# A change to a kernel

A Trainium2 kernel in raw Bass. Each change is traced through the code before it is run; then its result is given, and at the end why.

## The inputs

The reference program's inputs, by name, type and shape:

~~~text
x: float32 [50000, 256]
src: int32 [25000]
dst: int32 [25000]
edge_attr_64: float32 [25000, 64]
L0_gnn_W: float32 [256, 256]
L0_gnn_b: float32 [256]
L1_gnn_W: float32 [256, 256]
L1_gnn_A: float32 [1, 576]
~~~

## The kernel

This version passes the check below. Parts that the changes do not touch are left out, as marked.

~~~python
from contextlib import ExitStack
import numpy as np
import concourse.bass as bass
from concourse import mybir
F32 = mybir.dt.float32
BF16 = mybir.dt.bfloat16
I32 = mybir.dt.int32
ALU = mybir.AluOpType
ACT = mybir.ActivationFunctionType
P = 128
N, D, E, DE = 50000, 256, 25000, 64
HALVES = D // P
GT = 7
TILES = 196
GROUPS = TILES // GT
GE = GT * P
EPAD = TILES * P
HT = TILES // 2
# ... lines 19 to 23 left out
ALPHA = 0.2
BIG = 1e37
PAD_DST = 65535
FAR = 65536
# ... lines 28 to 45 stand in the diff
        return blocks[g][:, half * HB * D:(half + 1) * HB * D]
    def is_group(g):
        return not isinstance(g, int) or 0 <= g < GROUPS
    def wait(engine, semaphore, count):
        if not isinstance(count, int) or count > 0:
            engine.wait_ge(semaphore, count)
    def every_group(engine, turn, apart=2):
        for g in (0, 1):
            turn(g, g, 0)
        with engine.Fori(1, (GROUPS - apart) // 2) as i:
            for s in range(2):
                turn(2 * i + s, s, i)
        for g in range(GROUPS - apart, GROUPS):
            turn(g, g % 2, g // 2)
    ctx = ExitStack()
    with ctx:
        def sb(name, shape, dt=F32):
            return ctx.enter_context(nc.sbuf_tensor(name, shape, dt))
        def ps(name, shape, dt=F32):
            return ctx.enter_context(nc.psum_tensor(name, shape, dt))
        def sem(name):
            return ctx.enter_context(nc.semaphore(name))
        def pair(name):
            return [sem(f"{name}{s}") for s in range(2)]
        w0_sb = sb("w0_sb", [P, HALVES, D])
        b0_all = sb("b0_all", [P, D])
        relu_b0 = sb("relu_b0", [P, D])
        u_src = sb("u_src", [P, D])
        u_dst = sb("u_dst", [P, D])
        u_sum = sb("u_sum", [P, 1])
# ... lines 76 to 87 stand in the diff
        match_l = sb("match_l", [P, TILES])
        code_l = sb("code_l", [P, TILES])
        dst_score = sb("dst_score", [P, TILES])
        logit_l = sb("logit_l", [P, TILES])
        weight_l = sb("weight_l", [P, TILES])
        per_total = sb("per_total", [P, TILES])
        src_rows_sb = sb("src_rows_sb", [P, 2, GT, D])
        dst_rows_sb = sb("dst_rows_sb", [P, 2, GT, D])
        dst_line_sb = sb("dst_line_sb", [P, 2, GE], I32)
        src_line_sb = sb("src_line_sb", [HT, 2, GE], I32)
        same = sb("same", [P, 2, GE])
        carries = sb("carries", [P, 2, GE])
        below = sb("below", [HT, 2, 2, GE], BF16)
        sums_t = sb("sums_t", [P, 2, D])
        proj = sb("proj", [P, 2 * GT, D])
        carried = sb("carried", [P, 2, D])
        scrap = sb("scrap", [P, GT, D], BF16)
        idx_now = sb("idx_now", [P, 2, 2, GT], I32)
# ... lines 106 to 112 left out
        e_rstd = sb("e_rstd", [P, GT])
        e_bias = sb("e_bias", [P, GT])
        e_dot = sb("e_dot", [P, 2, GT])
        e_tmp = sb("e_tmp", [P, GT])
        tile_first = sb("tile_first", [HT, 2])
        keep_f, keep_r, lead_f, lead_r = (sb(n, [HT, 2, P])[:] for n in ("keep_f", "keep_r", "lead_f", "lead_r"))
        step_hi = sb("step_hi", [HT, 2, CODE], BF16)
        step_lo = sb("step_lo", [HT, 2, CODE], BF16)
        XB = RB * D
# ... lines 122 to 135 left out
        def view(parts, *shape):
            n = int(np.prod(shape))
            a = arena[0:parts, taken[0]:taken[0] + n]
            taken[0] += n
            if len(shape) == 2:
                a = a.rearrange("p (a b) -> p a b", a=shape[0])
            return a
        def rows(parts=HT):
            return view(parts, 2, P)
        a_dst, a_prev, a_next, a_up, a_up_next = (rows().bitcast(I32) for _ in range(5))
# ... lines 146 to 148 left out
        r_int, r_int2 = rows().bitcast(I32), rows().bitcast(I32)
        code_sb = view(HT, 2, 2)
        whole = view(1, 4, TILES)
        chain_row = view(1, TILES + 2)
        l_a, l_b = view(P, TILES), view(P, TILES)
        l_next, l_src = (view(P, TILES).bitcast(I32) for _ in range(2))
# ... lines 155 to 161 stand in the diff
        ps_y = ps("ps_y", [P, 2, 512])
        ps_d = ps("ps_d", [P, 3, 512])
        ps_m = ps("ps_m", [P, 512])
        loaded = sem("loaded")
        consts_ready = sem("consts_ready")
# ... lines 167 to 170 left out
        tails_row = sem("tails_row")
        chain_ready = sem("chain_ready")
        chain_cols = sem("chain_cols")
        flip_ready = sem("flip_ready")
# ... lines 175 to 180 stand in the diff
        moves_open = sem("moves_open")
        x_loaded = pair("x_loaded")
        one_stored = pair("one_stored")
        two_stored = pair("two_stored")
# ... lines 185 to 187 left out
        search_ready, match_done = sem("search_ready"), sem("match_done")
        row_loaded = pair("row_loaded")
        row_kept = pair("row_kept")
        row_staged, row_dotted, logit_done = sem("row_staged"), sem("row_dotted"), sem("logit_done")
        row_turned = sem("row_turned")
        row_turn_copied = sem("row_turn_copied")
# ... lines 194 to 200 stand in the diff
                self.src_loaded = pair(tag + "_src_loaded")
                self.dst_loaded = pair(tag + "_dst_loaded")
                self.stored = pair(tag + "_stored")
                self.select_ready = sem(tag + "_select_ready")
                self.t_ready = sem(tag + "_t_ready")
                self.t_copied = sem(tag + "_t_copied")
                self.y_ready = sem(tag + "_y_ready")
                self.y_copied = sem(tag + "_y_copied")
# ... lines 209 to 214 left out
                self.rstd_ready = sem(tag + "_rstd_ready")
                self.bias_ready = sem(tag + "_bias_ready")
                self.normed = sem(tag + "_normed")
# ... lines 218 to 224 stand in the diff
                (w0_sb[:], w0_t.rearrange("(h p) n -> p h n", p=P)),
# ... lines 226 to 241 stand in the diff
            def half_of(a, s, half):
                return a[:, s, half * HB:(half + 1) * HB].rearrange("p r d -> p (r d)")
            def load_x(g, s, half):
                sp.dma_start(half_of(x_in, s, half), block_of(x_blocks, x, g, half)).then_inc(x_loaded[s], DMA)
            def store_x(g, s, half):
                sp.wait_ge(x_normed, 2 * g + half + 1)
                sp.sem_inc(moves_open, 1)
                if isinstance(g, int) and g == GROUPS - 1 and half == 0:
                    sp.wait_ge(one_stored[1 - s], DMA * GROUPS)
                    sp.wait_ge(two_stored[1 - s], DMA * GROUPS)
                sp.dma_start(block_of(t_blocks, table[0:N, :], g, half), half_of(x_one, s, half)).then_inc(one_stored[s], DMA)
                sp.dma_start(block_of(o_blocks, out, g, half), half_of(x_two, s, half)).then_inc(two_stored[s], DMA)
            def store_rep(g, s):
                sp.wait_ge(one.normed, g + 1)
                sp.dma_start(rep_blocks[g], dst_rows_sb[:, s].rearrange("p k d -> p (k d)")).then_inc(one.stored[s], DMA)
            def move_one(g, s, it):
                if is_group(g + 2):
                    load_line(one, g + 2, s, True)
                if is_group(g - 1):
                    store_x(g - 1, 1 - s, 1)
                if is_group(g + 1):
                    load_x(g + 1, 1 - s, 1)
                if is_group(g - 1):
                    store_rep(g - 1, 1 - s)
                store_x(g, s, 0)
                if is_group(g + 2):
# ... lines 268 to 272 left out
            every_group(sp, move_one, 4)
            store_x(GROUPS - 1, 1, 1)
            store_rep(GROUPS - 1, 1)
            for s in range(2):
                sp.wait_ge(one_stored[s], DMA * GROUPS)
# ... lines 278 to 284 stand in the diff
                if is_group(g):
                    sp.wait_ge(row_projected, GT * (g + 1))
                    sp.dma_start(by_edge[g], proj[:, s * GT:(s + 1) * GT].rearrange("p k d -> p (k d)")).then_inc(row_kept[s], DMA)
            every_group(sp, attr_and_keep)
            keep(GROUPS - 1, 1)
            def load_two(g, s, it):
                load_line(two, g, s, False)
                wait(sp, two.y_ready, GT * (g - 1))
                sp.dma_start(src_rows_sb[:, s].rearrange("p k d -> p (k d)"), by_edge[g]).then_inc(two.src_loaded[s], DMA)
                wait(sp, two.summed, g - 1)
                sp.dma_start(dst_rows_sb[:, s].rearrange("p k d -> p (k d)"), rep_blocks[g]).then_inc(two.dst_loaded[s], DMA)
            for s in range(2):
                sp.wait_ge(row_kept[s], DMA * GROUPS // 2)
                sp.wait_ge(one.stored[s], DMA * GROUPS // 2)
            sp.wait_ge(row_dotted, GROUPS)
            every_group(sp, load_two)
        @block.gpsimd
        def _(pool):
            nc.gpsimd.memset(ident[:], 0.0).then_inc(consts_ready, 1)
            nc.gpsimd.memset(dst_rows_sb[:], 0.0).then_inc(consts_ready, 1)
            nc.gpsimd.memset(zeros_r, 0.0).then_inc(consts_ready, 1)
            nc.gpsimd.memset(ones_r, 1.0).then_inc(consts_ready, 1)
            nc.gpsimd.iota(lane_code[:], [[GT, P]], base=1, channel_multiplier=0,
                           allow_small_or_imprecise_dtypes=True).then_inc(consts_ready, 1)
            pool.wait_ge(consts_ready, 5)
# ... lines 310 to 315 stand in the diff
                    out=dst, out_offset=None, in_=src,
                    in_offset=bass.IndirectOffsetOnAxis(ap=idx[:, k:k + 1], axis=0),
                    bounds_check=bound, oob_is_err=False).then_inc(done_sem, DMA)
            def gather_src(g, s, it):
                wait(pool, one.src_loaded[s], GT * DMA * it)
                nc.gpsimd.tensor_copy(idx_now[:, s, 0, :], src_idx[:, bass.ds(g * GT, GT)]).then_inc(src_staged, 1)
                wait(pool, one.t_ready, GT * (g - 1))
                pool.wait_ge(src_staged, g + 1)
                pool.sem_inc(gathers_open, 1)
                for k in range(GT):
                    gather(src_rows_sb[:, s, k, :], x, idx_now[:, s, 0], k, N - 1, one.src_loaded[s])
            def gather_dst(g, s, it):
                wait(pool, one.dst_loaded[s], GT * DMA * it)
                nc.gpsimd.tensor_copy(idx_now[:, s, 1, :], rep_idx[:, bass.ds(g * GT, GT)]).then_inc(one.staged, 1)
                wait(pool, one.stored[s], DMA * it)
                pool.wait_ge(one.staged, g + 1)
                pool.sem_inc(gathers_open, 1)
                for k in range(GT):
                    gather(dst_rows_sb[:, s, k, :], x, idx_now[:, s, 1], k, N - 1, one.dst_loaded[s])
            def gathers_one(g, s, it):
                if is_group(g + 1):
# ... lines 337 to 340 left out
            for s in range(2):
                pool.wait_ge(one_stored[s], DMA * GROUPS)
                pool.wait_ge(one.stored[s], DMA * GROUPS // 2)
            pool.wait_ge(match_done, GROUPS + 1)
# ... lines 345 to 355 stand in the diff
                pool.wait_ge(one.src_loaded[s], GT * DMA * GROUPS // 2)
                pool.wait_ge(one.dst_loaded[s], GT * DMA * GROUPS // 2)
            every_group(pool, gather_row)
            for s in range(2):
                pool.wait_ge(two_stored[s], DMA * GROUPS)
                pool.wait_ge(row_loaded[s], GT * DMA * GROUPS // 2)
            def scatter(g, s, it):
# ... lines 363 to 369 stand in the diff
                        out=out, out_offset=bass.IndirectOffsetOnAxis(ap=idx_now[:, s, 1, k:k + 1], axis=0),
                        in_=finished[:, s * GT + k, :], in_offset=None,
                        bounds_check=N - 1, oob_is_err=False).then_inc(two.stored[s], DMA)
            every_group(pool, scatter)
            for s in range(2):
                pool.wait_ge(two.stored[s], GT * DMA * GROUPS // 2)
        @block.tensor
        def _(pe):
            pe.wait_ge(wide_ready, 1)
            for j in range(2):
                for h in range(HALVES):
                    last = nc.tensor.matmul(ps_y[:, j, 0:D], att_wide[:, 2 * j + h, :], w1_nat[:, h, :],
# ... lines 382 to 399 left out
            def to_rows(n, lanes):
                pe.wait_ge(flip_ready, n + 1)
                for h in range(2):
                    last = nc.tensor.transpose(ps_m[0:HT, h * P:(h + 1) * P], lanes[:, h * HT:(h + 1) * HT], ident[:])
# ... lines 404 to 414 left out
            def search(g, s):
                pe.wait_ge(one.select_ready, g + 1)
                wait(pe, match_done, g)
                for k in range(GT):
                    into = ps_d[:, k // 3, k % 3 * CODE:(k % 3 + 1) * CODE]
# ... lines 420 to 423 left out
            def slot_of(s, k):
                return (GT * s + k) % 2
            def project(g, s, k, w, t_copied, y_copied, stop):
                slot = slot_of(s, k)
                pe.wait_ge(t_copied, GT * g + k + 1)
                wait(pe, y_copied, GT * g + k - 1)
                for h in range(HALVES):
                    last = nc.tensor.matmul(ps_y[:, slot, 0:D], sums_t[:, slot, h * P:(h + 1) * P], w[:, h, :],
                                            start=h == 0, stop=stop and h == HALVES - 1)
                return last
            def add_one(g, s, it):
                search(g, s)
                pe.wait_ge(one.src_loaded[s], GT * DMA * (it + 1))
                def sums(k):
                    wait(pe, one.t_copied, GT * g + k - 1)
                    for h in range(HALVES):
                        last = nc.tensor.matmul(ps_t[:, slot_of(s, k), h * P:(h + 1) * P],
                                                src_rows_sb[:, s, k, h * P:(h + 1) * P],
                                                same[:, s, k * P:(k + 1) * P], start=True, stop=True)
                    last.then_inc(one.t_ready, 1)
                def finish(k):
                    slot = slot_of(s, k)
                    project(g, s, k, w0_sb, one.t_copied, one.y_copied, False)
                    nc.tensor.matmul(ps_y[:, slot, 0:D], same[:, s, k * P:(k + 1) * P], b0_all[:], start=False, stop=False)
                    wait(pe, one.y_copied, GT * g + k)
                    nc.tensor.matmul(ps_y[:, slot, 0:D], carries[:, s, k * P:(k + 1) * P], carried[:, 1 - slot, :],
                                     start=False, stop=True).then_inc(one.y_ready, 1)
                sums(0)
                for k in range(1, GT):
                    sums(k)
                    finish(k - 1)
# ... lines 455 to 466 stand in the diff
                    for h in range(HALVES):
                        last = nc.tensor.transpose(ps_t[:, slot_of(s, k), h * P:(h + 1) * P],
                                                   src_rows_sb[:, s, k, h * P:(h + 1) * P], ident[:])
                    last.then_inc(row_turned, 1)
                def finish(k):
                    project(g, s, k, w1_sb, row_turn_copied, row_projected, True).then_inc(row_projecting, 1)
                turn(0)
                for k in range(1, GT):
# ... lines 475 to 481 stand in the diff
            wholes_to_row(2)
            to_rows(3, l_a)
            scan_turns(1, r_b, 0)
            to_rows(4, l_b)
# ... lines 486 to 490 left out
            def add_two(g, s, it):
                pe.wait_ge(two.select_ready, g + 1)
                pe.wait_ge(two.src_loaded[s], DMA * (it + 1))
                for k in range(GT):
                    slot = slot_of(s, k)
                    very_first = isinstance(g, int) and g == 0 and k == 0
                    wait(pe, two.y_copied, GT * g + k - 1)
                    last = nc.tensor.matmul(ps_y[:, slot, 0:D], same[:, s, k * P:(k + 1) * P], src_rows_sb[:, s, k, :],
                                            start=True, stop=very_first)
                    if not very_first:
                        pe.wait_ge(two.y_copied, GT * g + k)
                        before = proj[:, s * GT + k - 1, :] if k else carried[:, 0, :]
                        last = nc.tensor.matmul(ps_y[:, slot, 0:D], carries[:, s, k * P:(k + 1) * P], before,
                                                start=False, stop=True)
                    last.then_inc(two.y_ready, 1)
            every_group(pe, add_two)
        @block.scalar
        def _(act):
            def slot_of(s, k):
                return (GT * s + k) % 2
            def copies_one(g, s, k):
                if k < GT:
                    act.wait_ge(one.t_ready, GT * g + k + 1)
                    nc.scalar.copy(sums_t[:, slot_of(s, k), :], ps_t[:, slot_of(s, k), 0:D]).then_inc(one.t_copied, 1)
                if k:
                    slot = slot_of(s, k - 1)
                    act.wait_ge(one.y_ready, GT * g + k)
                    if k == 1:
                        wait(act, one.normed, g - 1)
                    nc.scalar.activation(proj[:, GT * s + k - 1, :], ps_y[:, slot, 0:D], ACT.Relu)
                    nc.scalar.copy(carried[:, slot, :], ps_y[:, slot, 0:D]).then_inc(one.y_copied, 1)
            def node_rstd(g):
                wait(act, x_normed, 2 * g)
                act.wait_ge(n_inv_ready, g + 1)
                nc.scalar.activation(n_rstd[:], n_inv[:], ACT.Sqrt).then_inc(n_rstd_ready, 1)
            def node_norm(g, s, it, r):
                if r == 0:
                    act.wait_ge(n_bias_ready, g + 1)
                    wait(act, one_stored[s], 2 * DMA * it)
                    wait(act, two_stored[s], 2 * DMA * it)
                nc.scalar.activation(x_one[:, s, r, :], x_in[:, s, r, :], ACT.Identity,
                                     bias=n_bias[:, 0, r:r + 1], scale=n_rstd[:, 0, r:r + 1])
                last = nc.scalar.activation(x_two[:, s, r, :], x_in[:, s, r, :], ACT.Identity,
# ... lines 534 to 557 stand in the diff
                    node_norm(g, s, it, 2 * k)
# ... lines 559 to 570 stand in the diff
                        act.wait_ge(row_turned, GT * g + k + 1)
                        nc.scalar.copy(sums_t[:, slot_of(s, k), :], ps_t[:, slot_of(s, k), 0:D]).then_inc(row_turn_copied, 1)
                    if k:
                        act.wait_ge(row_projecting, GT * g + k)
                        if k == 1:
                            wait(act, row_kept[s], DMA * it)
                        nc.scalar.copy(proj[:, GT * s + k - 1, :], ps_y[:, slot_of(s, k - 1), 0:D]).then_inc(row_projected, 1)
            every_group(act, copies_rows)
            act.wait_ge(exp_ready, 1)
            nc.scalar.activation(r_e, r_e, ACT.Exp).then_inc(exp_done, 1)
# ... lines 581 to 604 stand in the diff
            steps = [0]
            def link(ins):
                steps[0] += 1
                ins.then_inc(dve_step, 1)
# ... lines 609 to 614 left out
            def seg_scan(n, vals, into, reverse, biggest):
                flags = (ban_r if reverse else ban_f) if biggest else (keep_r if reverse else keep_f)
                leads = (nolead_r if reverse else nolead_f) if biggest else (lead_r if reverse else lead_f)
                whole_row = whole[:, 2 * biggest + reverse, :]
                start = -BIG if biggest else 0.0
                op0, op1 = (ALU.add, ALU.max) if biggest else (ALU.mult, ALU.add)
                way = slice(None, None, -1) if reverse else slice(None)
                for h in range(2):
                    last = v.tensor_tensor_scan(into[:, h, way], flags[:, h, way], vals[:, h, way], start, op0, op1)
                last.then_inc(tails_ready, 1)
                row = chain_row[:, 0:TILES] if reverse else chain_row[:, 1:TILES + 1]
                link(v.memset(chain_row[:, TILES:TILES + 1] if reverse else chain_row[:, 0:1], start))
                dve.wait_ge(tails_row, n + 1)
                v.tensor_tensor_scan(row[:, way], whole_row[:, way], ps_m[0:1, 0:TILES][:, way], start,
                                     op0, op1).then_inc(chain_ready, 1)
                dve.wait_ge(chain_cols, n + 1)
                link_all(v.scalar_tensor_tensor(into[:, h, :], leads[:, h, :], ps_m[0:HT, 256 + h:257 + h],
                                                into[:, h, :], op0, op1) for h in range(2))
            def copy_wholes(n):
                dve.wait_ge(flipped, n + 1)
                for j in range(2):
                    v.tensor_copy(whole[:, j, :], ps_m[0:1, j * TILES:(j + 1) * TILES])
# ... lines 637 to 643 stand in the diff
                v.tensor_tensor(keep_r, a_dst, a_next, ALU.is_equal),
                v.tensor_tensor(rep_l[:], dst_l[:], l_next, ALU.not_equal),
                v.tensor_scalar(src_next1[:], src_idx[:], 1.0, None, ALU.add),
                v.tensor_copy(tile_first[:], a_dst[:, :, 0]),
                v.tensor_scalar(r_b, a_dst, 1.0, None, ALU.add),
                v.tensor_scalar(r_c, a_up, 1.0, None, ALU.add),
                v.tensor_tensor(r_d, a_dst, a_next, ALU.not_equal),
                v.tensor_tensor(r_e, a_up, a_up_next, ALU.not_equal),
            ))
            v.tensor_copy(att_wide, att_cols[:].unsqueeze(2).to_broadcast([P, 4, P])).then_inc(wide_ready, 1)
# ... lines 654 to 659 stand in the diff
            link(v.tensor_copy(r_int, r_b))
            link(v.tensor_single_scalar(r_int2, r_int, 255, ALU.bitwise_and))
            link(v.tensor_copy(r_c, r_int2))
            link_all((
# ... lines 664 to 667 left out
                v.tensor_scalar(l_a, rep_l[:], -1.0, -float(FAR), ALU.add, ALU.mult),
            ))
            link(v.tensor_tensor(rep_idx[:], l_a, dst_l[:], ALU.add))
# ... lines 671 to 674 left out
            link(v.reciprocal(per_count[:], ps_m[:, 0:TILES]))
            dve.wait_ge(u_ready, 1)
            link_all((v.tensor_copy(u_src[:], ps_y[:, 0, 0:D]), v.tensor_copy(u_dst[:], ps_y[:, 1, 0:D])))
            v.reduce_sum(u_sum[:], u_dst[:], axis=mybir.AxisListType.X).then_inc(setup_done, 1)
            dve.wait_ge(setup_done, 1)
            def cols(a, g):
# ... lines 681 to 696 stand in the diff
            def aggregate(stats, twice, gap, sq, part, stat, aggr, g):
                dve.wait_ge(stat, g + 1)
                v.tensor_tensor(twice[:], stats[:, :, 1], stats[:, :, 4], ALU.add)
                v.tensor_tensor(sq[:], stats[:, :, 2], stats[:, :, 5], ALU.add)
                v.tensor_tensor(gap[:], stats[:, :, 1], stats[:, :, 4], ALU.subtract).then_inc(aggr, 1)
                dve.wait_ge(aggr, 3 * g + 1)
                v.scalar_tensor_tensor(gap[:], gap[:], 0.25, gap[:], ALU.mult, ALU.mult).then_inc(aggr, 1)
                dve.wait_ge(aggr, 3 * g + 2)
                v.scalar_tensor_tensor(part[:], sq[:], 1.0 / D, gap[:], ALU.mult, ALU.add).then_inc(aggr, 1)
                dve.wait_ge(aggr, 3 * g + 3)
            def node_stats(g, s, it):
                dve.wait_ge(x_loaded[s], 2 * DMA * (it + 1))
                v.tensor_tensor(x_in[:, s], x_in[:, s], relu_b0[:].unsqueeze(1).to_broadcast([P, RB, D]),
                                ALU.add).then_inc(x_shifted, 1)
# ... lines 711 to 715 left out
                v.tensor_scalar(n_var[:, 0, :], n_part[:], EPS, None, ALU.add)
                v.tensor_scalar(n_var[:, 1, :], n_part[:], 1.0 + EPS, EPS * EPS, ALU.mult, ALU.add).then_inc(n_vars, 1)
                dve.wait_ge(n_vars, g + 1)
                v.reciprocal(n_inv[:], n_var[:]).then_inc(n_inv_ready, 1)
            def node_bias(g):
                dve.wait_ge(n_rstd_ready, g + 1)
                v.scalar_tensor_tensor(n_bias[:], n_twice[:].unsqueeze(1).to_broadcast([P, 2, RB]), -0.5, n_rstd[:],
                                       ALU.mult, ALU.mult).then_inc(n_bias_ready, 1)
            def finish_stats(ly, g, s):
                for k in range(GT):
                    last = v.bn_stats(e_stats[:, k, :], proj[:, s * GT + k, :])
                last.then_inc(ly.stat, 1)
                aggregate(e_stats, e_twice, e_gap, e_sq, e_part, ly.stat, ly.aggr, g)
                v.tensor_scalar(e_var[:], e_part[:], EPS, None, ALU.add).then_inc(ly.vars, 1)
                dve.wait_ge(ly.vars, g + 1)
                v.reciprocal(e_inv[:], e_var[:]).then_inc(ly.inv_ready, 1)
            def finish_bias(ly, g):
                dve.wait_ge(ly.rstd_ready, g + 1)
                v.scalar_tensor_tensor(e_bias[:], e_twice[:], -0.5, e_rstd[:], ALU.mult, ALU.mult).then_inc(ly.bias_ready, 1)
            def finish_one(g, s, it):
                dve.wait_ge(one.y_copied, GT * (g + 1))
# ... lines 737 to 743 left out
                for k in range(GT):
                    v.tensor_tensor_reduce(out=scrap[:, k, :], in0=proj[:, s * GT + k, :], in1=u_dst[:], scale=1.0, scalar=0.0,
                                           op0=ALU.mult, op1=ALU.add, accum_out=e_dot[:, 0, k:k + 1])
                finish_stats(one, g, s)
            def score_one(g):
                dve.wait_ge(one.rstd_ready, g + 1)
                v.tensor_tensor(e_tmp[:], e_dot[:, 0, :], e_rstd[:], ALU.mult)
                finish_bias(one, g)
                dve.wait_ge(one.bias_ready, g + 1)
                v.scalar_tensor_tensor(cols(dst_score, g), e_bias[:], u_sum[:], e_tmp[:], ALU.mult, ALU.add)
            def match(g):
                dve.wait_ge(search_ready, g + 1)
                for k in range(GT):
                    at = k % 3 * CODE
                    v.scalar_tensor_tensor(scrap[:, k, 0:P], ps_d[:, k // 3, at:at + P], col(src_next1, g, k), lane_code[:],
                                           ALU.is_equal, ALU.mult, accum_out=col(match_l, g, k))
                v.tensor_copy(code_l[:, bass.ds(g * GT, 6)].rearrange("p (a b) -> p a b", b=3),
                              ps_d[:, 0:2, 0:3 * CODE].rearrange("p a (b c) -> p a b c", c=CODE)[:, :, :, P])
                v.tensor_copy(col(code_l, g, 6), ps_d[:, 2, P:P + 1]).then_inc(match_done, 1)
            def turn_one(g, s, it):
                if is_group(g + 1):
                    selectors(g + 1, 1 - s, it + s)
                node_stats(g, s, it)
                if is_group(g - 1):
                    score_one(g - 1)
                finish_one(g, s, it)
                if is_group(g + 1):
# ... lines 771 to 774 left out
            link_all((v.tensor_scalar(weight_l[:], match_l[:], 0.0, None, ALU.is_gt),
                      v.scalar_tensor_tensor(per_total[:], match_l[:], -1.0, code_l[:], ALU.add, ALU.add)))
            link(v.tensor_tensor(per_total[:], per_total[:], src_idx[:], ALU.subtract))
            link(v.tensor_tensor(per_total[:], per_total[:], weight_l[:], ALU.mult))
# ... lines 779 to 793 stand in the diff
                dve.wait_ge(one_stored[s], DMA * GROUPS)
                dve.wait_ge(two_stored[s], DMA * GROUPS)
            link_all([v.tensor_scalar(ban, keep, 1.0, BIG, ALU.subtract, ALU.mult)
                      for ban, keep in ((ban_f, keep_f), (ban_r, keep_r), (nolead_f, lead_f), (nolead_r, lead_r))]
                     + [v.tensor_tensor(l_a, dst_score[:], rep_l[:], ALU.mult), v.tensor_copy(l_b, logit_l[:]),
                        v.tensor_copy(dst_float, dst_l[:])])
# ... lines 800 to 809 left out
            link(v.tensor_tensor(r_c, rows_of_ps(), r_b, ALU.add))
            link(v.scalar_tensor_tensor(r_c, r_c, ALPHA, r_c, ALU.mult, ALU.max))
# ... lines 812 to 819 left out
            link(v.tensor_copy(weight_l[:], ps_m[:, 0:TILES]))
            v.tensor_copy(r_b, r_f).then_inc(flip_ready, 1)
            dve.wait_ge(flipped, 7)
            link(v.scalar_tensor_tensor(per_total[:], ps_m[:, 0:TILES], -1.0, rep_l[:], ALU.add, ALU.mult))
# ... lines 824 to 835 stand in the diff
                for k in range(GT):
                    row = proj[:, s * GT + k, :]
                    last = v.scalar_tensor_tensor(row, row, col(per_total, g, k), dst_rows_sb[:, s, k, :],
                                                  ALU.mult, ALU.add)
                last.then_inc(two.summed, 1)
                dve.wait_ge(two.summed, g + 1)
                finish_stats(two, g, s)
            def turn_two(g, s, it):
                if is_group(g + 1):
                    selectors_two(g + 1, 1 - s, it + s)
                if is_group(g - 1):
                    finish_bias(two, g - 1)
# ... lines 848 to 850 left out
            finish_bias(two, GROUPS - 1)
def kernel(x, src, dst, edge_attr_64, L0_gnn_W, L0_gnn_b, L1_gnn_W, L1_gnn_A):
    import concourse.bacc as bacc
    from concourse.bass_utils import run_bass_kernel_spmd
    def padded(a, before, after):
        return np.concatenate([np.asarray(before, np.int32),
                               np.asarray(a, np.int32), np.asarray(after, np.int32)])
    def lanes(line):
        return np.ascontiguousarray(line.reshape(TILES, P).T)
    def rows(line):
        return np.ascontiguousarray(line.reshape(2, HT, P).transpose(1, 0, 2))
    src, dst = np.asarray(src), np.asarray(dst)
    src_line = padded(src, [], [0] * (EPAD - E))
    dst_line = padded(dst, [], [PAD_DST] * (EPAD - E))
    dst_next = np.append(dst_line[1:], np.int32(-1))
# ... lines 866 to 884 stand in the diff
    nc = bacc.Bacc("TRN2", target_bir_lowering=False, num_devices=1)
    args = [nc.dram_tensor(name, a.shape, mybir.dt.from_np(a.dtype), kind="ExternalInput").ap()
            for name, a in arrays.items()]
    out = nc.dram_tensor("out", (N, D), F32, kind="ExternalOutput").ap()
    gnn_kernel(nc, *args, out)
    r = run_bass_kernel_spmd(nc, [arrays], core_ids=[0])
    return r.results[0]["out"]
~~~

## The check

Each version is built for the chip and then run in the instruction-level simulator with its race detector on. The run must end, and the outputs must be finite and agree with the reference within bounds. A version can fail by a data race, a semaphore race, a deadlock, NaN or inf, wrong values, a read of memory that it has not written, or a refusal by the build. The simulator fills memory that was never written with NaN and refuses most reads of bytes that still belong to an earlier tile.

## Change 1, to the kernel above

~~~diff
--- before.py
+++ after.py
@@ -28,18 +28,19 @@
 CODE = P + 1
 assert BLOCK * (GROUPS - 1) < N <= BLOCK * GROUPS and GROUPS % 2 == 0 and TILES == GROUPS * GT
 DMA = 16
-def gnn_kernel(nc, x, src_lane, src_line, dst_line, dst_lane, dst_next_lane, dst_carry_lane,
-               dst_rows, dst_prev_rows, dst_next_rows, dst_up_rows, dst_up_next_rows, code_step,
-               attr_t, w0_t, w1_t, w1, b0, att, out):
+def gnn_kernel(nc, x, src_lane, src_line, dst_line, dst_lane, dst_next_lane, dst_rows, dst_prev_rows, dst_next_rows, dst_up_rows, dst_up_next_rows, code_step,
+               attr_lane, w0_t, w1_t, w1, b0, att, out):
     table = nc.dram_tensor("row_table", (N + EPAD, D), F32).ap()
     by_edge = nc.dram_tensor("rows_by_edge", (GROUPS, P, GT * D), F32).ap()
+    lead_line = nc.dram_tensor("lead_line", (EPAD,), F32).ap()
     x_blocks = x[0:BLOCK * (GROUPS - 1), :].rearrange("(g p r) d -> g p (r d)", p=P, r=RB)
     t_blocks = table[0:BLOCK * (GROUPS - 1), :].rearrange("(g p r) d -> g p (r d)", p=P, r=RB)
     o_blocks = out[0:BLOCK * (GROUPS - 1), :].rearrange("(g p r) d -> g p (r d)", p=P, r=RB)
     rep_blocks = table[N:N + EPAD, :].rearrange("(g p k) d -> g p (k d)", p=P, k=GT)
     src_groups = src_line.rearrange("(g e) -> g e", e=GE)
     dst_groups = dst_line.rearrange("(g e) -> g e", e=GE)
-    attr_groups = attr_t.rearrange("f (g e) -> g f e", e=GE)
+    lead_groups = lead_line.rearrange("(g o e) -> g o e", o=1, e=GE)
+    attr_groups = attr_lane.rearrange("p (g k) f -> g p (k f)", k=GT)
     def block_of(blocks, whole, g, half):
         if isinstance(g, int) and g == GROUPS - 1:
             return whole[LAST_BLOCK:N, :].rearrange("(p r) d -> p (r d)", r=RB)[:, half * HB * D:(half + 1) * HB * D]
@@ -76,12 +77,11 @@
         ident = sb("ident", [P, P])
         lane_code = sb("lane_code", [P, P])
         att_cols = sb("att_cols", [P, 4])
-        att_edge = sb("att_edge", [DE, 1])
+        att_edge = sb("att_edge", [P, DE])
         src_idx = sb("src_idx", [P, TILES], I32)
         rep_idx = sb("rep_idx", [P, TILES], I32)
         row_idx = sb("row_idx", [P, TILES], I32)
         dst_l = sb("dst_l", [P, TILES], I32)
-        carry_l = sb("carry_l", [P, TILES], I32)
         src_next1 = sb("src_next1", [P, TILES])
         rep_l = sb("rep_l", [P, TILES])
         per_count = sb("per_count", [P, TILES])
@@ -155,7 +155,7 @@
         w1_nat = view(P, HALVES, D)
         w1_sb = view(P, HALVES, D)
         dst_float = view(P, TILES)
-        attr_sb = view(DE, 2, GE)
+        attr_sb = view(P, 2, GT * DE)
         att_wide = view(P, 4, P)
         finished = view(P, 2 * GT, D)
         ps_t = ps("ps_t", [P, 2, 512])
@@ -175,6 +175,8 @@
         flipped = sem("flipped")
         exp_ready = sem("exp_ready")
         exp_done = sem("exp_done")
+        leads_ready = sem("leads_ready")
+        leads_stored = sem("leads_stored")
         setup_done = sem("setup_done")
         src_staged = sem("src_staged")
         gathers_open = sem("gathers_open")
@@ -194,7 +196,7 @@
         row_projecting = sem("row_projecting")
         row_projected = sem("row_projected")
         attr_loaded = pair("attr_loaded")
-        attr_done = sem("attr_done")
+        attr_scaled = sem("attr_scaled")
         class Layer:
             def __init__(self, tag):
                 self.line_loaded = pair(tag + "_line_loaded")
@@ -218,7 +220,7 @@
                 self.staged = sem(tag + "_staged")
         one, two = Layer("a"), Layer("b")
         block = ctx.enter_context(nc.Block())
-        SETUP_LOADS = 15
+        SETUP_LOADS = 14
         @block.sync
         def _(sp):
             for dst, src in (
@@ -226,16 +228,20 @@
                 (w1_nat, w1.rearrange("(h p) n -> p h n", p=P)),
                 (b0_all[:], b0.partition_broadcast(P)),
                 (att_cols[:], att[0:2 * D].rearrange("(c p) -> p c", p=P)),
-                (att_edge[:], att[2 * D:2 * D + DE].rearrange("(p c) -> p c", c=1)),
-                (src_idx[:], src_lane), (dst_l[:], dst_lane), (carry_l[:], dst_carry_lane),
+                (att_edge[:], att[2 * D:2 * D + DE].partition_broadcast(P)),
+                (src_idx[:], src_lane), (dst_l[:], dst_lane),
                 (l_next, dst_next_lane), (a_dst, dst_rows), (a_prev, dst_prev_rows),
                 (a_next, dst_next_rows), (a_up, dst_up_rows), (a_up_next, dst_up_next_rows),
                 (code_sb, code_step),
             ):
                 sp.dma_start(dst, src, allow_slow_non_contiguous=True).then_inc(loaded, DMA)
+            sp.wait_ge(leads_ready, 1)
+            sp.dma_start(lead_line.rearrange("(h t e) -> t h e", h=2, e=P), lead_f).then_inc(leads_stored, DMA)
             sp.wait_ge(setup_done, 1)
+            sp.wait_ge(leads_stored, DMA)
             def load_line(ly, g, s, with_src):
-                wait(sp, ly.select_ready, g - 1)
+                wait(sp, ly.y_ready, GT * (g - 1))
+                sp.dma_start(carries[P - 1:P, s, :], lead_groups[g]).then_inc(ly.line_loaded[s], DMA)
                 sp.dma_start(dst_line_sb[:, s, :], dst_groups[g].partition_broadcast(P)).then_inc(ly.line_loaded[s], DMA)
                 if with_src:
                     sp.dma_start(src_line_sb[:, s, :], src_groups[g].partition_broadcast(HT)).then_inc(ly.line_loaded[s], DMA)
@@ -278,7 +284,7 @@
                 sp.wait_ge(two_stored[s], DMA * GROUPS)
             sp.dma_start(w1_sb, w1_t.rearrange("(h p) n -> p h n", p=P)).then_inc(loaded, DMA)
             def attr_and_keep(g, s, it):
-                wait(sp, attr_done, g - 1)
+                wait(sp, logit_done, g - 1)
                 sp.dma_start(attr_sb[:, s, :], attr_groups[g]).then_inc(attr_loaded[s], DMA)
                 keep(g - 1, 1 - s)
             def keep(g, s):
@@ -310,6 +316,7 @@
             nc.gpsimd.affine_select(out=ident[:], in_=ident[:], compare_op=ALU.not_equal, fill=1.0,
                                     base=0, pattern=[[-1, P]], channel_multiplier=1).then_inc(consts_ready, 1)
             nc.gpsimd.memset(carried[:], 0.0).then_inc(consts_ready, 1)
+            nc.gpsimd.memset(carries[:], 0.0).then_inc(consts_ready, 1)
             pool.wait_ge(setup_done, 1)
             def gather(dst, src, idx, k, bound, done_sem):
                 pool.indirect_dma_start(
@@ -345,11 +352,12 @@
             def gather_row(g, s, it):
                 wait(pool, row_loaded[s], GT * DMA * it)
                 nc.gpsimd.tensor_copy(idx_now[:, s, 0, :], row_idx[:, bass.ds(g * GT, GT)]).then_inc(row_staged, 1)
-                wait(pool, row_turned, GT * (g - 1))
+                pool.wait_ge(row_staged, g + 1)
                 wait(pool, row_dotted, g - 1)
-                pool.wait_ge(row_staged, g + 1)
                 pool.sem_inc(gathers_open, 1)
                 for k in range(GT):
+                    wait(pool, row_turned, GT * (g - 2) + k + 1)
+                    pool.sem_inc(gathers_open, 1)
                     gather(src_rows_sb[:, s, k, :], table, idx_now[:, s, 0], k, N + EPAD - 1, row_loaded[s])
             pool.wait_ge(one.t_ready, TILES)
             for s in range(2):
@@ -363,7 +371,7 @@
                 wait(pool, two.stored[s], GT * DMA * it)
                 nc.gpsimd.tensor_copy(idx_now[:, s, 1, :], rep_idx[:, bass.ds(g * GT, GT)]).then_inc(two.staged, 1)
                 pool.wait_ge(two.staged, g + 1)
-                pool.wait_ge(two.normed, g + 1)
+                pool.wait_ge(two.normed, GT * (g + 1))
                 pool.sem_inc(gathers_open, 1)
                 for k in range(GT):
                     pool.indirect_dma_start(
@@ -455,12 +463,6 @@
                 finish(GT - 1)
             every_group(pe, add_one)
             def rows_of(g, s, it):
-                pe.wait_ge(attr_loaded[s], DMA * (it + 1))
-                wait(pe, logit_done, g - 1)
-                for k in range(GT):
-                    last = nc.tensor.matmul(ps_d[:, s, k:k + 1], attr_sb[:, s, k * P:(k + 1) * P], att_edge[:],
-                                            start=True, stop=True)
-                last.then_inc(attr_done, 1)
                 pe.wait_ge(row_loaded[s], GT * DMA * (it + 1))
                 def turn(k):
                     wait(pe, row_turn_copied, GT * g + k - 1)
@@ -475,7 +477,6 @@
                     turn(k)
                     finish(k - 1)
                 finish(GT - 1)
-            pe.wait_ge(match_done, GROUPS)
             pe.wait_ge(one.y_copied, TILES)
             pe.wait_ge(loaded, (SETUP_LOADS + 1) * DMA)
             every_group(pe, rows_of)
@@ -534,24 +535,20 @@
                                             bias=n_bias[:, 1, r:r + 1], scale=n_rstd[:, 1, r:r + 1])
                 if r % HB == HB - 1:
                     last.then_inc(x_normed, 1)
-            def in_place(s, k):
-                return dst_rows_sb[:, s, k, :]
-            def apart(s, k):
-                return finished[:, s * GT + k, :]
-            def edge_rstd(ly, g):
-                wait(act, ly.normed, g)
+            def edge_rstd(ly, g, each):
+                wait(act, ly.normed, each * g)
                 act.wait_ge(ly.inv_ready, g + 1)
                 nc.scalar.activation(e_rstd[:], e_inv[:], ACT.Sqrt).then_inc(ly.rstd_ready, 1)
-            def edge_norm(ly, g, s, into):
-                act.wait_ge(ly.bias_ready, g + 1)
-                for k in range(GT):
-                    last = nc.scalar.activation(into(s, k), proj[:, GT * s + k, :], ACT.Identity,
+            def edge_norm(g, s):
+                act.wait_ge(one.bias_ready, g + 1)
+                for k in range(GT):
+                    last = nc.scalar.activation(dst_rows_sb[:, s, k, :], proj[:, GT * s + k, :], ACT.Identity,
                                                 bias=e_bias[:, k:k + 1], scale=e_rstd[:, k:k + 1])
-                last.then_inc(ly.normed, 1)
+                last.then_inc(one.normed, 1)
             def turn_one(g, s, it):
                 node_rstd(g)
                 if is_group(g - 1):
-                    edge_norm(one, g - 1, 1 - s, in_place)
+                    edge_norm(g - 1, 1 - s)
                 for k in range(GT):
                     if is_group(g + 1):
                         copies_one(g + 1, 1 - s, k)
@@ -559,12 +556,12 @@
                     node_norm(g, s, it, 2 * k + 1)
                 if is_group(g + 1):
                     copies_one(g + 1, 1 - s, GT)
-                edge_rstd(one, g)
+                edge_rstd(one, g, 1)
             act.wait_ge(setup_done, 1)
             for k in range(GT + 1):
                 copies_one(0, 0, k)
             every_group(act, turn_one)
-            edge_norm(one, GROUPS - 1, 1, in_place)
+            edge_norm(GROUPS - 1, 1)
             def copies_rows(g, s, it):
                 for k in range(GT + 1):
                     if k < GT:
@@ -581,24 +578,31 @@
             for s in range(2):
                 act.wait_ge(one.stored[s], DMA * GROUPS // 2)
                 act.wait_ge(row_kept[s], DMA * GROUPS // 2)
-            def copies_two(g, s):
-                wait(act, two.normed, g - 1)
-                for k in range(GT):
-                    act.wait_ge(two.y_ready, GT * g + k + 1)
-                    last = nc.scalar.copy(proj[:, GT * s + k, :], ps_y[:, slot_of(s, k), 0:D])
-                    if k == GT - 1:
-                        last = nc.scalar.copy(carried[:, 0, :], ps_y[:, slot_of(s, k), 0:D])
-                    last.then_inc(two.y_copied, 1)
+            def copy_two(g, s, k):
+                wait(act, two.normed, GT * (g - 2) + k + 1)
+                act.wait_ge(two.y_ready, GT * g + k + 1)
+                last = nc.scalar.copy(proj[:, GT * s + k, :], ps_y[:, slot_of(s, k), 0:D])
+                if k == GT - 1:
+                    last = nc.scalar.copy(carried[:, 0, :], ps_y[:, slot_of(s, k), 0:D])
+                last.then_inc(two.y_copied, 1)
+            def norm_two(g, s, k):
+                if k == 0:
+                    act.wait_ge(two.bias_ready, g + 1)
+                nc.scalar.activation(finished[:, s * GT + k, :], proj[:, GT * s + k, :], ACT.Identity,
+                                     bias=e_bias[:, k:k + 1], scale=e_rstd[:, k:k + 1]).then_inc(two.normed, 1)
             def turn_two(g, s, it):
-                if is_group(g - 1):
-                    edge_norm(two, g - 1, 1 - s, apart)
-                if is_group(g + 1):
-                    copies_two(g + 1, 1 - s)
-                edge_rstd(two, g)
+                for k in range(GT + 1):
+                    if k < GT and is_group(g - 1):
+                        norm_two(g - 1, 1 - s, k)
+                    if k and is_group(g + 1):
+                        copy_two(g + 1, 1 - s, k - 1)
+                edge_rstd(two, g, GT)
                 wait(act, two.stored[s], GT * DMA * it)
-            copies_two(0, 0)
+            for k in range(GT):
+                copy_two(0, 0, k)
             every_group(act, turn_two)
-            edge_norm(two, GROUPS - 1, 1, apart)
+            for k in range(GT):
+                norm_two(GROUPS - 1, 1, k)
         @block.vector
         def _(dve):
             v = nc.vector
@@ -637,7 +641,7 @@
                 link_all(v.tensor_scalar(whole[:, 2 + j, :], ps_m[0:1, j * TILES:(j + 1) * TILES], 1.0, BIG,
                                          ALU.subtract, ALU.mult) for j in range(2))
             dve.wait_ge(loaded, SETUP_LOADS * DMA)
-            dve.wait_ge(consts_ready, 7)
+            dve.wait_ge(consts_ready, 8)
             link_all((
                 v.tensor_scalar(relu_b0[:], b0_all[:], 0.0, None, ALU.max),
                 v.tensor_tensor(keep_f, a_dst, a_prev, ALU.is_equal),
@@ -654,6 +658,8 @@
             link_all(v.tensor_tensor_scan(into[:, h, way], keep[:, h, way], zeros_r[:, h, :], 1.0, ALU.mult, ALU.add)
                      for into, keep, way in ((lead_f, keep_f, slice(None)), (lead_r, keep_r, slice(None, None, -1)))
                      for h in range(2))
+            v.memset(l_b, 0.0).then_inc(leads_ready, 1)
+            dve.wait_ge(leads_ready, 1)
             v.memset(l_b, 0.0).then_inc(flip_ready, 1)
             link_all((v.tensor_tensor(r_b, r_b, r_d, ALU.mult), v.tensor_tensor(r_c, r_c, r_e, ALU.mult)))
             link(v.tensor_tensor(r_b, r_b, r_c, ALU.subtract))
@@ -681,16 +687,13 @@
                 return a[:, bass.ds(g * GT, GT)]
             def col(a, g, k):
                 return a[:, bass.ds(g * GT + k, 1)]
-            def equal_lines(into, g, s, lanes):
-                return v.tensor_tensor(into[:, s, :].rearrange("p (k e) -> p k e", k=GT),
-                                       dst_line_sb[:, s, :].rearrange("p (k e) -> p k e", k=GT),
-                                       cols(lanes, g).unsqueeze(2).to_broadcast([P, GT, P]), ALU.is_equal)
             def selectors(g, s, it):
-                dve.wait_ge(one.line_loaded[s], 2 * DMA * (it + 1))
+                dve.wait_ge(one.line_loaded[s], 3 * DMA * (it + 1))
                 wait(dve, one.y_ready, GT * (g - 1))
                 wait(dve, search_ready, g - 1)
-                equal_lines(same, g, s, dst_l)
-                equal_lines(carries, g, s, carry_l)
+                v.tensor_tensor(same[:, s, :].rearrange("p (k e) -> p k e", k=GT),
+                                dst_line_sb[:, s, :].rearrange("p (k e) -> p k e", k=GT),
+                                cols(dst_l, g).unsqueeze(2).to_broadcast([P, GT, P]), ALU.is_equal)
                 for h in range(2):
                     last = v.tensor_scalar(below[:, h, s, :], src_line_sb[:, s, :], tile_first[:, h:h + 1], None, ALU.is_ge)
                 last.then_inc(one.select_ready, 1)
@@ -779,15 +782,19 @@
             v.tensor_tensor(row_idx[:], per_total[:], src_idx[:], ALU.add).then_inc(match_done, 1)
             score_one(GROUPS - 1)
             def dots(g, s, it):
+                dve.wait_ge(attr_loaded[s], DMA * (it + 1))
+                attrs = attr_sb[:, s, :].rearrange("p (k f) -> p k f", k=GT)
+                v.tensor_tensor(attrs, attrs, att_edge[:].unsqueeze(1).to_broadcast([P, GT, DE]), ALU.mult).then_inc(attr_scaled, 1)
+                wait(dve, logit_done, g)
+                dve.wait_ge(attr_scaled, g + 1)
+                v.reduce_sum(e_tmp[:], attrs, axis=mybir.AxisListType.X)
                 dve.wait_ge(row_loaded[s], GT * DMA * (it + 1))
-                wait(dve, logit_done, g)
                 for k in range(GT):
                     last = v.tensor_tensor_reduce(out=scrap[:, k, :], in0=src_rows_sb[:, s, k, :], in1=u_src[:], scale=1.0,
                                                   scalar=0.0, op0=ALU.mult, op1=ALU.add, accum_out=e_dot[:, s, k:k + 1])
                 last.then_inc(row_dotted, 1)
                 dve.wait_ge(row_dotted, g + 1)
-                dve.wait_ge(attr_done, g + 1)
-                v.tensor_tensor(cols(logit_l, g), e_dot[:, s, :], ps_d[:, s, 0:GT], ALU.add).then_inc(logit_done, 1)
+                v.tensor_tensor(cols(logit_l, g), e_dot[:, s, :], e_tmp[:], ALU.add).then_inc(logit_done, 1)
             every_group(dve, dots)
             dve.wait_ge(logit_done, GROUPS)
             for s in range(2):
@@ -824,12 +831,12 @@
             link(v.tensor_scalar(per_total[:], per_total[:], 1.0, None, ALU.add))
             link(v.reciprocal(per_total[:], per_total[:]))
             def selectors_two(g, s, it):
-                dve.wait_ge(two.line_loaded[s], DMA * (it + 1))
+                dve.wait_ge(two.line_loaded[s], 2 * DMA * (it + 1))
                 wait(dve, two.y_ready, GT * (g - 1))
                 for k in range(GT):
-                    v.tensor_scalar(same[:, s, k * P:(k + 1) * P], dst_line_sb[:, s, k * P:(k + 1) * P],
-                                    col(dst_float, g, k), col(weight_l, g, k), ALU.is_equal, ALU.mult)
-                equal_lines(carries, g, s, carry_l).then_inc(two.select_ready, 1)
+                    last = v.tensor_scalar(same[:, s, k * P:(k + 1) * P], dst_line_sb[:, s, k * P:(k + 1) * P],
+                                           col(dst_float, g, k), col(weight_l, g, k), ALU.is_equal, ALU.mult)
+                last.then_inc(two.select_ready, 1)
             def finish_two(g, s, it):
                 dve.wait_ge(two.y_copied, GT * (g + 1))
                 dve.wait_ge(two.dst_loaded[s], DMA * (it + 1))
@@ -866,19 +873,18 @@
     dst_prev = np.insert(dst_line[:-1], 0, np.int32(-1))
     dst_up = np.concatenate([np.full(P, -1, np.int32), dst_line[:-P]])
     dst_up_next = np.concatenate([np.full(P, -1, np.int32), dst_next[:-P]])
-    dst_carry = np.full((P, TILES), -1, np.int32)
-    dst_carry[P - 1, 1:] = dst_line[P - 1:-P:P]
     code = N + np.arange(TILES) // GT * GE + np.arange(TILES) % GT
     step = np.diff(code, prepend=0)
     code_step = np.stack([step // 256 * 256, step % 256], -1).astype(np.float32).reshape(2, HT, 2).transpose(1, 0, 2)
-    attr_t = np.concatenate([np.asarray(edge_attr_64).T, np.zeros((DE, EPAD - E), np.float32)], 1)
+    attr = np.concatenate([np.asarray(edge_attr_64), np.zeros((EPAD - E, DE), np.float32)])
+    attr_lane = np.ascontiguousarray(attr.reshape(TILES, P, DE).transpose(1, 0, 2))
     w0, w1 = np.asarray(L0_gnn_W), np.asarray(L1_gnn_W)
     arrays = {
         "x": np.asarray(x), "src_lane": lanes(src_line), "src_line": src_line, "dst_line": dst_line,
-        "dst_lane": lanes(dst_line), "dst_next_lane": lanes(dst_next), "dst_carry_lane": dst_carry,
+        "dst_lane": lanes(dst_line), "dst_next_lane": lanes(dst_next),
         "dst_rows": rows(dst_line), "dst_prev_rows": rows(dst_prev), "dst_next_rows": rows(dst_next),
         "dst_up_rows": rows(dst_up), "dst_up_next_rows": rows(dst_up_next),
-        "code_step": np.ascontiguousarray(code_step), "attr_t": np.ascontiguousarray(attr_t),
+        "code_step": np.ascontiguousarray(code_step), "attr_lane": attr_lane,
         "w0_t": np.ascontiguousarray(w0.T), "w1_t": np.ascontiguousarray(w1.T), "w1": w1,
         "b0": np.asarray(L0_gnn_b), "att": np.asarray(L1_gnn_A)[0],
     }
~~~

### Trace

1. The hunks in order.
- Signature: `dst_carry_lane` goes, `attr_t` becomes `attr_lane`. New DRAM `lead_line` (EPAD floats), with view `lead_groups`; `attr_groups` becomes a view of `attr_lane`.
- SBUF: `att_edge` becomes [P, DE], `carry_l` goes, `attr_sb` becomes `view(P, 2, GT * DE)`.
- Semaphores: `leads_ready`, `leads_stored` and `attr_scaled` come, `attr_done` goes. `SETUP_LOADS` becomes 14.
- Sync: `lead_f` is stored to `lead_line`. `load_line` waits on `y_ready` and also loads `carries[P - 1:P, s, :]`. The attr load waits on `logit_done`.
- Pool: a memset of `carries`, a per-tile `row_turned` wait in `gather_row`, and scatter on `GT * (g + 1)`.
- PE: the attr matmuls go, with two `attr_done`/`logit_done` lines and `match_done`.
- ACT: copies and norms of layer two interleave, and `two.normed` counts tiles.
- DVE: a memset for `leads_ready`, selectors without `carries`, and attr products in `dots`.
- Host: the arrays change.

2. Setup counts. The loads listed are w0_sb, w1_nat, b0_all, att_cols, att_edge, src_idx, dst_l, l_next, a_dst, a_prev, a_next, a_up, a_up_next and code_sb: 14, as `SETUP_LOADS` says. `consts_ready` collects 5 + affine_select + `carried` + `carries` = 8, as DVE waits. The array dictionary goes x, src_lane, src_line, dst_line, dst_lane, dst_next_lane, five row arrays, code_step, attr_lane, w0_t, w1_t, w1, b0, att. That is the order of the signature.

3. Is `lead_f` finished before its DMA? The scans run in `link_all`, then `v.memset(l_b, 0.0).then_inc(leads_ready, 1)` follows on the same engine. The body of `link_all` is left out. The VectorE queue is strict FIFO, which the Trainium skill states on its PSUM page, but that page's order does not give visibility by itself. The later memset's increment is preceded by the scans in the queue, and `setup_done` further on uses the same chained style. The printed writers of `lead_f` are only these scans. The second memset of `l_b` is held by `dve.wait_ge(leads_ready, 1)`. Sync then waits `leads_stored` at 16 before any `load_line`, so the DRAM read-after-write is closed by a completion count.

4. Does `lead_line` carry the old values? `(h t e) -> t h e` places tile h*98+t, the inverse of the host's `rows`. The scan gives keep*state from 1.0: lane e is 1 while every lane from 0 to e equals its predecessor, the first being compared with the last lane of the tile before. The old row was equality with that lane. These agree for grouped destinations, which `rep_l` and the segment scans also use. Tile 0 has prev -1, so 0, as before. Tile 195 has 40 real lanes, and lead falls to 0 by lane 40 for the padding. Values agree.

5. Who writes the other 127 partitions of `carries`? Pool's memset does, ordered by `consts_ready` 8, then DVE, `setup_done`, then Sync. Nothing else rewrites them, so the matmul multiplies finite `carried` rows by zero. `lead_groups[g]` is [1, 896] and so is the destination.

6. Slot reuse of `carries`. For group g the load waits `y_ready >= 7(g-1)`, so for g=2 it waits 7: all tiles of group 0. The `carries` matmul itself increments `y_ready`, and it followed `select_ready` 1, so `dst_line_sb` and `src_line_sb` of that slot were read too. The PE reaches the new row through DVE's `3 * DMA * (it + 1)` and `select_ready`. For layer two the count is 2 loads, and `2 * DMA * (it + 1)` matches. Groups 0 and 1 of layer two have no wait, but `one.stored` in full precedes `every_group(sp, load_two)`, and that follows the last `one.normed`, hence all `one.y_ready`.

7. Can Sync now deadlock in layer one? `move_one(g)` begins by waiting for PE to finish group g (g=2: 21). PE's group 2 needs ACT's copies in `turn_one(1)`, interleaved with `node_norm(1)`. That needs x of group 1, whose second half is loaded in `move_one(0)`, and for group g-1 the stores of group g-3, both issued by `move_one(g-2)`. `edge_norm(g-2)` and `score_one(g-2)` need no later Sync move. Destination gathers of group g need the store of g-2, issued in `move_one(g-1)`. `select_ready` for group g needs its lines, loaded in `move_one(g-2)`. Lines 268 to 272 and 771 to 774 are left out, but a match of group g-1 asks only for searches already run. At g=25 the last such load is group 27, waiting 182 = 7*26. No cycle appears.

8. `dots`. `attr_groups[g]` is [128, 448], fitting `attr_sb[:, s, :]`, and lane p of tile t is edge t*128+p, matching `src_lane`. The load waits `logit_done >= g-1`, so for g=2 it waits 1: group 0's reduction precedes its logit. The product is in place, then `attr_scaled >= g+1` covers the reduce. `e_tmp` is rewritten only after `logit_done >= g`, and read after `row_dotted >= g+1`, whose instruction is queued after the reduce. Both inputs start at partition 0, so the quadrant hang does not arise. Reducing X over 64 yields [128, 7]. Sync's `keep(g-1)` follows the load and needs only rows of g-1, so no circle.

9. The removed PE waits. `match_done` protected `ps_d`, which `rows_of` no longer writes. `ps_t` and `ps_y` keep their own `row_turn_copied` and `row_projected` waits, and rows arrive only after Pool's `match_done` of GROUPS+1.

10. `gather_row`: for g=0, k=6 the count is -7, and for g=1, k=6 it is 0, so no wait. For g=2, k=0 it is 1, tile 0 of group 0, exactly the slot overwritten. For g=27, k=6 it is 182, the last tile of group 25. `row_dotted >= g-1` still covers DVE's reader, and the added `sem_inc` only raises `gathers_open`, which no printed line waits on.

11. Layer two on ACT. `turn_two(1)`: norm(0, k) precedes copy(2, k), which waits `7*0+k+1`, already issued on ACT. Before that norm, `bias_ready` 1 comes from `finish_bias(two, 0)` in DVE's turn 1, after `selectors_two(2)`; that needs `y_ready` 7 and the lines of group 2, which Sync loads after `y_ready` 7. All earlier work. `e_rstd` is rewritten after `two.normed >= 7g`, and `e_bias` after that `rstd_ready`, so the norms have read both. DVE's statistics on `proj` of g-1 precede `inv_ready`, so the copy overwrites nothing live. PE's `before` rows are read by matmuls whose `y_ready` precedes the last copy, hence before `finish_two`. `finished` is guarded by `two.stored[s]` at `112 * it` at the turn's end; group 27 waits 13 scatters on slot 1. Scatter waits 7(g+1), up to 196, equal to the increments made.

12. Arena. `attr_sb` shrinks from 1792 to 896 floats per partition, so `att_wide` and `finished` move down. It now uses partitions 64 to 127, but its load follows all `one_stored` and `two_stored`, and setup's use of `att_wide` ends before `setup_done`. `att_edge` grows 252 bytes while `carry_l` frees 784, so space falls.

13. Weighing: nothing found leads to a failure. The riskiest new access is the DMA into partition 127 of `carries` against PE's earlier reads, closed by `wait(sp, ly.y_ready, GT * (g - 1))`. The next is the tighter Sync wait in step 7, where some lines are unseen. The forecast is a pass.

Verdict before the run: it passes the check (chance of passing: 86 in 100).

### Result

The version passed the check.

## Why change 1 passed

A near version deadlocked:

~~~text
DeadlockException: Deadlock detected!
simulate(): machine quiescent with 14 timeline(s) still parked — deadlock:
  Core 0: ACT waits for an instruction of its own.
  The program has branches, so an instruction said to be still to come may never run.
  Core 0: ACT is stuck at I-3349 (EventSemaphore, just before kernel.py:585): b_normed (Sem193) is 0 and must be >= 1. ACT I-3371 (Activation, kernel.py:592) would add 1, but comes 15 instructions after this wait, on the same engine; 5 more instructions would add to it.
[cut]
~~~

From that version to this one (the hunks that bear on the fault; 3 others are left out):

~~~diff
--- before.py
+++ after.py
@@ -580,6 +580,5 @@
                 act.wait_ge(row_kept[s], DMA * GROUPS // 2)
             def copy_two(g, s, k):
-                if k == 0:
-                    wait(act, two.normed, g - 1)
+                wait(act, two.normed, GT * (g - 2) + k + 1)
                 act.wait_ge(two.y_ready, GT * g + k + 1)
                 last = nc.scalar.copy(proj[:, GT * s + k, :], ps_y[:, slot_of(s, k), 0:D])
@@ -590,15 +589,13 @@
                 if k == 0:
                     act.wait_ge(two.bias_ready, g + 1)
-                norm = nc.scalar.activation(finished[:, s * GT + k, :], proj[:, GT * s + k, :], ACT.Identity,
-                                            bias=e_bias[:, k:k + 1], scale=e_rstd[:, k:k + 1])
-                if k == GT - 1:
-                    norm.then_inc(two.normed, 1)
+                nc.scalar.activation(finished[:, s * GT + k, :], proj[:, GT * s + k, :], ACT.Identity,
+                                     bias=e_bias[:, k:k + 1], scale=e_rstd[:, k:k + 1]).then_inc(two.normed, 1)
             def turn_two(g, s, it):
-                for k in range(GT):
-                    if is_group(g + 1):
-                        copy_two(g + 1, 1 - s, k)
-                    if is_group(g - 1):
+                for k in range(GT + 1):
+                    if k < GT and is_group(g - 1):
                         norm_two(g - 1, 1 - s, k)
-                edge_rstd(two, g)
+                    if k and is_group(g + 1):
+                        copy_two(g + 1, 1 - s, k - 1)
+                edge_rstd(two, g, GT)
                 wait(act, two.stored[s], GT * DMA * it)
             for k in range(GT):
~~~

The place most easily broken is layer two's interleaving on ACT, where one engine both raises `two.normed` and waits on it. Copying tile k of group g+1 overwrites the `proj` slot that the norm of tile k of group g-1 reads.

In the passing version `turn_two` issues `norm_two(g - 1, 1 - s, k)` and then `copy_two(g + 1, 1 - s, k - 1)`. Each norm adds 1. In turn 1 the copy of tile k of group 2 waits for `GT * (g - 2) + k + 1` = k + 1, which norms of group 0 earlier in the same queue supply. `edge_rstd(two, g, GT)` and scatter's `GT * (g + 1)` use the same unit.

The near version issued the copy first, waiting for `g - 1` = 1 at k = 0 of group 2, while only the norm at `k == GT - 1` raised the count. The message agrees: ACT is stuck with b_normed 0, needing 1, and the Activation that would add it comes 15 instructions later on ACT.

The rule follows from code and message: an engine cannot pass a wait whose only increments stand later in its own stream. Before the change, `edge_norm(two, ...)` stood ahead of `copies_two`. The simulator pass does not settle a chip run (not run).

The trace in hindsight. Step 11 decided it: it found that "norm(0, k) precedes copy(2, k), which waits `7*0+k+1`", and recounted the new unit up to 196. That is exactly where the near version hung. Step 3 leaned on `link_all`, whose body is left out, and step 7 on the unseen lines 268 to 272 and 771 to 774. Step 4 assumed grouped destinations. The pass settles these doubts for the simulated run: no deadlock from the tighter `y_ready` wait, and no race reported on `lead_f` or `carries`.

To carry over. When two loops on one engine are interleaved and one waits on a semaphore the other raises, check that every wait's count is reached by increments already issued on that engine, and that every other waiter uses the new unit.
